# A change to a kernel

A Trainium2 kernel in raw Bass. Each change is traced through the code before it is run; then its result is given, and at the end why.

## The inputs

The reference program's inputs, by name, type and shape:

~~~text
L0_attn_a_x: float32 [4, 1024, 128]
L0_attn_a_cantor_coords: float32 [256]
L0_attn_a_Wq: float32 [128, 128]
L0_attn_a_Wk: float32 [128, 128]
L0_attn_a_Wv: float32 [128, 128]
L0_attn_a_Wo: float32 [128, 128]
L0_attn_a_bo: float32 [128]
L0_attn_b_Wq: float32 [128, 128]
L0_attn_b_bq: float32 [128]
L0_attn_b_Wk: float32 [128, 128]
L0_attn_b_bk: float32 [128]
L0_attn_b_Wv: float32 [128, 128]
L0_attn_b_bv: float32 [128]
L0_attn_b_Wo: float32 [128, 128]
L0_attn_b_bo: float32 [128]
L0_ffn_gate_w: float32 [128, 8]
L0_ffn_w1: float32 [8, 128, 512]
L0_ffn_w2: float32 [8, 512, 128]
~~~

## The kernel

This version passes the check below. Parts that the changes do not touch are left out, as marked.

~~~python
from contextlib import ExitStack
import numpy as np
import concourse.bass as bass
from concourse import mybir
F32 = mybir.dt.float32
BF16 = mybir.dt.bfloat16
U16 = mybir.dt.uint16
U32 = mybir.dt.uint32
I32 = mybir.dt.int32
ALU = mybir.AluOpType
ACT = mybir.ActivationFunctionType
AX_X = mybir.AxisListType.X
P = 128
B, S, C = 4, 1024, 128
H, D = 16, 8
J, G = 4, 4
ROWS = P // J
TB = S // P
TT = B * TB
QB = 64
NBLK = S // QB
# ... lines 22 to 24 left out
KEYS_A = 2 * QB
QH = 32
KEYS_H = QH + WIN
NG = 8
KEYS_B = QB + NG
EXT_B = NBLK * KEYS_B
GLOBALS = [int(v) for v in np.linspace(0, S - 1, NG).astype(np.int64)]
E, F = 8, 512
FC = F // P
# ... lines 34 to 39 stand in the diff
assert ST % LOT == 0
LOTS = ST // LOT
HB = NBLK // 2
HKEYS = 576
# ... lines 44 to 52 left out
RING = 3
# ... lines 54 to 59 left out
    return (np.ascontiguousarray(a, dtype=np.float32).view(np.uint32) >> 16).astype(np.uint16)
def constants():
# ... lines 62 to 79 left out
    stack = np.zeros((P, G), np.float32)
    stack[np.arange(P), (np.arange(P) // D) % G] = 1
    sums = np.broadcast_to(np.repeat(np.eye(G), D, axis=1).reshape(1, G * ROWS), (P, G * ROWS))
# ... lines 83 to 90 stand in the diff
class Signal:
    def __init__(self, ctx, nc, name, events, by=1):
        self.sem = ctx.enter_context(nc.semaphore(name))
# ... lines 94 to 98 left out
        self.engine, self.reached = engine, {}
    def wait_ge(self, signal, value):
        if self.reached.get(signal, 0) < value:
            self.engine.wait_ge(signal.sem, value)
            self.reached[signal] = value
def order(step):
# ... lines 105 to 107 left out
    def route(l, u):
        stages = []
        for b in range(u * B // U, (u + 1) * B // U):
            stages += [*(("moments", "f", l, b, h) for h in range(2)), *(("norm", "f", l, b, h) for h in range(4))]
        for c in range(UT // 4):
            stages += [("fturn", l, u, c), ("gates", l, u, c), ("tops", l, u, c)]
# ... lines 114 to 119 stand in the diff
        first, second = PAIRS[ring[0] % 3], PAIRS[(ring[0] + 1) % 3]
        ring[0] += 2
        return (*first, *second)
    def attention(l):
        n_tiles = B * TB
        beside = {}
# ... lines 126 to 169 left out
        for c, (p, slot) in enumerate((((11, "V"), (12, "V"), (18, "V"), (19, "V")),
                                       ((11, "M"), (12, "M"), (19, "M"), (20, "M")))[l]):
# ... lines 172 to 205 left out
        assert not beside
    def experts(l, early, late):
        step("load", l, 0, 0, None)
# ... lines 209 to 215 stand in the diff
                while done[i] < len(stages) and done[i] < len(stages) * (m - 1 - start) / within:
                    step(*stages[done[i]], (6, 7))
                    done[i] += 1
            if m < n_tiles:
                step("own_w1", *at(m), None)
# ... lines 221 to 232 stand in the diff
    experts(0, [*route(0, 1), ("scatter", 0, 1, 0, UT)], combine(0, 0) + prepare(1, 0))
    attention(1)
    experts(1, [*route(1, 1), ("scatter", 1, 1, 0, UT)], combine(1, 0))
    for stage in combine(1, 1):
# ... lines 237 to 240 left out
    if kind in ("keys", "queries", "values_in", "output", "gscore"):
        return [5]
    if kind in ("score", "exps"):
# ... lines 244 to 248 left out
    if kind in ("gquery", "fturn", "fold", "gturn", "gout"):
# ... lines 250 to 262 left out
def build(nc, x_in, w_a, bo_a, w_b, bo_b, b_cols_in, gate_w, w1, w2, masks_in, shifts_in, table_in, out):
    with ExitStack() as ctx:
        def sb(name, shape, dt=F32):
            return ctx.enter_context(nc.sbuf_tensor(name, shape, dt))
# ... lines 267 to 276 left out
        on = sb("on", [P, DEEP, P])
# ... lines 278 to 281 left out
        b_nat = sb("b_nat", [P, 2, C])
        b_cols = sb("b_cols", [P, 3])
        gate = sb("gate", [P, E])
# ... lines 285 to 291 stand in the diff
        veps = sb("veps", [P, TB])
        rstd = sb("rstd", [P, TB])
        shift = sb("shift", [P, TB])
        gq = sb("gq", [P, NG])
        gbd = sb("gbd", [P, H, NG])
        gp = sb("gp", [P, S])
        gs = sb("gs", [P, 4])
        turned = sb("turned", [P, NBLK * P])
        gpT = turned[:].rearrange("p (n q) -> p n q", q=P)
# ... lines 301 to 307 stand in the diff
        topi = sb("topi", [P, UT, 8], U32)
        topf = sb("topf", [P, UT, TOP])
# ... lines 310 to 312 left out
        wtop = sb("wtop", [P, U, TOP, UT, 1])
        hot = sb("hot", [P, TOP, UT, E])
        both = sb("both", [P, UT, E])
        whole = sb("whole", [P, UT, E])
        upto = sb("upto", [P, UT, E])
        rank = sb("rank", [P, UT, E])
        ones = sb("ones", [P, P])
        n_int = sb("n_int", [P, 2, E], U32)
# ... lines 321 to 341 stand in the diff
        shift_rows = (masks[:, 3 * P:4 * P], 2), (masks[:, 4 * P:5 * P], 2 + NG + 1)
        eye = table[:, 0:P]
# ... lines 344 to 353 stand in the diff
                           [list(whole_vz.ap[0]), [VZ, n * J], [ROWS, G], [1, D]])
        def vz_strip(part, blk, j):
            return bass.AP(vz[:].tensor, ((part * HB + blk) * J + j) * VZ, [list(vz[:].ap[0]), [ROWS, G], [1, D]])
        own_head = head_of.rearrange("p (h o) -> p h o", o=1).broadcast_to([P, H, NG])
        w1_flat = w1_sb[:].rearrange("c e f -> c (e f)")
        w2_flat = w2_sb[:].rearrange("f e k c -> f (e k c)")
# ... lines 360 to 370 stand in the diff
            return u * ST + n
        def tile_at(m):
            return m // ST, m % ST
# ... lines 374 to 378 left out
        stages, nth, fills, riding = [], {}, [0] * 8, set()
        def note(kind, *rest):
            key, bks = rest[:-1], rest[-1]
# ... lines 382 to 390 left out
        def fill(kind, *key, j=0):
            return nth[kind, key, j]
# ... lines 393 to 399 left out
        def events(kind):
            return [s[1:] for s in stages if s[0] == kind]
        def signal(name, its_events, by=1):
            return Signal(ctx, nc, name, its_events, by)
        full = [signal(f"full{i}", range(fills[i])) for i in range(8)]
        free = [signal(f"free{i}", range(fills[i])) for i in range(8)]
# ... lines 406 to 408 left out
        got_bo = [signal(f"got_bo{l}", [0], 16) for l in range(2)]
        got_w1, got_w2 = signal("got_w1", [0], 16), signal("got_w2", [0], 16)
# ... lines 411 to 417 stand in the diff
        centred = signal("centred", [key[:-1] for key in events("norm") if key[-1] == 0])
        normed = signal("normed", [(*key[:-1], t) for key in events("norm") for t in range(2 * key[-1], 2 * key[-1] + 2)])
        norms = [key[:-1] for key in events("norm") if key[-1] == 0]
# ... lines 421 to 435 left out
        ridden = signal("ridden", [s for s in stages if (s[0], s[1:]) in riding])
        routing = signal("routing", [(*key, what) for key in events("weigh") for what in ROUTING])
        wexp_done = signal("wexp_done", events("weigh"))
# ... lines 439 to 451 stand in the diff
                if kind in parts:
                    parts[kind](*rest)
            return step
# ... lines 455 to 476 left out
        def group_before(l, b, u, back=1):
# ... lines 478 to 483 left out
        def sync_program(engine):
            sp = Engine(engine)
            nc.sync.dma_start(x[:, 0:TB, :], x_dram[0]).then_inc(got_x[0].sem, 16)
            nc.sync.dma_start(table[:], table_in).then_inc(got_table.sem, 16)
# ... lines 488 to 493 left out
            def rows(l, b, u, bks):
                sp.wait_ge(negated, negated[l, b, u, "low"])
                sp.wait_ge(got_shifts, 16)
                before = attention_before(l, b)
                if before:
                    e_bk, e_n = fill("exps", *before, u * TG + TG - 1, j=J - 1)
                    sp.wait_ge(full[e_bk], e_n + 1)
                columns = slice(u * TG * BANK, (u + 1) * TG * BANK)
                for part in range(2):
                    strips = shifts[part:P:ROWS, columns].rearrange("j (r n) -> j r n", n=P)
                    for i in range(P // ROWS):
                        nc.sync.dma_start(strips[:, :, i * ROWS:(i + 1) * ROWS],
                                          neg[i * ROWS:i * ROWS + 4 * J, u % 2, part, :]).then_inc(row_in[u % 2].sem, 16)
            def load(l, u, lot, bks):
# ... lines 508 to 522 stand in the diff
                bk, nf = fill("second", l, u, n)
                sp.wait_ge(free[bk], nf + 1)
                if l:
                    for t in range(UT - 4, UT):
# ... lines 527 to 532 stand in the diff
                at = u * UT + t
# ... lines 534 to 540 stand in the diff
            mm, transpose = nc.tensor.matmul, nc.tensor.transpose
            def turn(l, b, c, bks):
                bk, n = fill("turn", l, b, c)
# ... lines 544 to 549 left out
            def keys(l, b, h, i, bks):
                bk, n = fill("keys", l, b, h, i)
                at, width = h * (S // 2, HKEYS)[l] + 512 * i, (512, HKEYS - 512)[i]
# ... lines 553 to 557 left out
            def queries(l, b, h, bks):
# ... lines 559 to 562 left out
            def score(l, b, t, bks):
# ... lines 564 to 577 left out
                for h in range(4):
                    blk = 2 * t + h // 2
                    part, cols = keys_of(l, blk)
                    first = cols.start + (QH * (h % 2) if l == 0 else 0)
# ... lines 582 to 587 left out
            def values_in(l, b, h, c, bks):
                n_keys, step = (KEYS_A, KEYS_B)[l], (QB, KEYS_B)[l]
# ... lines 590 to 597 left out
            def exps(l, b, t, bks):
                u = t // TG
                shift, n_rows = shift_rows[l]
# ... lines 601 to 616 left out
                for h in range(2):
                    blk = 2 * t + h
                    part, first = keys_of(l, blk)[0], keys_of(l, blk)[1].start
# ... lines 620 to 664 left out
            def fold(l, bks):
# ... lines 666 to 669 left out
                mm(bank[bk][:, 0:C], rden[:], w_attn[1][:, 3, :], start=True, stop=True).then_inc(full[bk].sem, 1)
# ... lines 671 to 688 left out
            def gturn(l, b, c, bks):
# ... lines 690 to 711 left out
            def fturn(l, u, c, bks):
                bk, n = fill("fturn", l, u, c)
# ... lines 714 to 720 stand in the diff
                ride, at = rides("gates", l, u, c)
                t_bk, t_n = fill("fturn", l, u, c)
# ... lines 723 to 730 left out
            def count(l, u, bks):
# ... lines 732 to 735 left out
                for j, counter in enumerate((ones[:], before)):
                    bk, n = fill("count", l, u, j=j)
                    first = at + (j * UT * E if ride else 0)
# ... lines 739 to 743 left out
            def xturn(l, u, n, bks):
                lot, r = n // LOT, (u * LOTS + n // LOT) % 2
# ... lines 746 to 752 stand in the diff
                second_weights[l, u, n] = nc.tensor.value_load(owner[0:1, u, n:n + 1], min_val=0, max_val=(E - 1) * F)
                m = nth_tile(u, n)
                bk, nf = fill("first", l, u, n)
# ... lines 756 to 758 left out
                pe.wait_ge(free[bk], nf)
# ... lines 760 to 763 left out
            def second(l, u, n, bks):
                weights = w2_flat[:, bass.DynSlice(second_weights.pop((l, u, n)), F)]
                bk, nf = fill("second", l, u, n)
                h_bk, h_n = fill("first", l, u, n)
                pe.wait_ge(free[h_bk], h_n + 1)
                pe.wait_ge(got_w2, 16)
                pe.wait_ge(free[bk], nf)
                for k in range(FC):
                    ins = mm(bank[bk][:, 0:C], hidT[:, nth_tile(u, n) % 2, k * P:(k + 1) * P], weights[:, k * C:(k + 1) * C],
                             start=k == 0, stop=k == FC - 1)
                ins.then_inc(full[bk].sem, 1)
# ... lines 775 to 779 left out
        def vector_program(engine):
            dve = Engine(engine)
            copy, ts, tt = nc.vector.tensor_copy, nc.vector.tensor_scalar, nc.vector.tensor_tensor
            stt, scan = nc.vector.scalar_tensor_tensor, nc.vector.tensor_tensor_scan
            nc.vector.memset(ones[:], 1.0).then_inc(made.sem, 1)
# ... lines 785 to 790 stand in the diff
                dve.wait_ge(*x_ready(l, b, h, site == "f"))
                tiles = range(4 * h, 4 * h + 4)
# ... lines 793 to 799 left out
                if h:
                    dve.wait_ge(measured, measured[site, l, b, h, "agg"])
                    ts(veps[:], mv[:, :, 1], EPS, None, ALU.add).then_inc(measured.sem, 1)
            def norm(site, l, b, h, bks):
# ... lines 804 to 809 left out
                stt(out=shift[:], in0=mv[:, :, 0], scalar=-1.0, in1=rstd[:], op0=ALU.mult, op1=ALU.mult).then_inc(
                    centred.sem, 1)
            def edges(l, b, bks):
# ... lines 813 to 815 left out
                if l == 0:
                    ends = ext[:, b % 2, :]
                    copy(ends[:, 0:PAD], ends[:, PAD:PAD + 1].broadcast_to([P, PAD]))
                    copy(ends[:, PAD + S:EXT_A], ends[:, PAD + S - 1:PAD + S].broadcast_to([P, PAD])).then_inc(edged.sem, 1)
# ... lines 820 to 825 left out
            def keys(l, b, h, i, bks):
                bk, n = fill("keys", l, b, h, i)
                width = (512, HKEYS - 512)[i]
# ... lines 829 to 834 left out
                ts(kk[:, h, 512 * i:512 * i + width], bank[bk][:, 0:width], b_cols[:, 1:2] if l else no_bias, None,
                   ALU.add).then_inc(free[bk].sem, 1)
            def score(l, b, t, bks):
                u = t // TG
                if group_before(l, b, u, 2):
                    dve.wait_ge(negated, negated[(*group_before(l, b, u, 2), "turned")])
# ... lines 841 to 843 left out
            def maxima(l, b, t, strips):
                n_keys, u = (KEYS_H, KEYS_B)[l], t // TG
                for j in strips:
                    bk, n = fill("score", l, b, t, j=j)
                    dve.wait_ge(full[bk], n + 1)
                    nc.vector.reduce_max(mx[:, u % 2, 4 * j:4 * j + 4],
                                         bank[bk][:, 0:4 * n_keys].rearrange("p (h k) -> p h k", h=4),
                                         AX_X).then_inc(free[bk].sem, 1)
            def rows(l, b, u, bks):
# ... lines 853 to 861 left out
                dve.wait_ge(negated, negated[l, b, u, "turned"])
                ts(neg[:, u % 2, 0, :], turned_mx[:, u % 2, :], -1.0, None, ALU.mult).then_inc(negated.sem, 1)
# ... lines 864 to 866 left out
            def sums(l, b, t, bks):
# ... lines 868 to 878 left out
                tt(on[:, t, :], bank[bk][:, 0:P], rden[:], ALU.mult).then_inc(free[bk].sem, 1)
# ... lines 880 to 903 left out
            def gquery_(l, b, bks):
# ... lines 905 to 914 left out
                tt(gbd[:], gq[:].rearrange("p (o n) -> p o n", o=1).broadcast_to([P, H, NG]), own_head,
                   ALU.mult).then_inc(gquery.sem, 1)
            def gmax_(l, b, bks):
                bk, n = fill("gscore", l, b, 1)
                dve.wait_ge(free[bk], n + 1)
                nc.vector.reduce_max(gs[:, 0:1], gp[:], AX_X).then_inc(gmax.sem, 1)
                dve.wait_ge(gmax, gmax[l, b, "max"])
                ts(gs[:, 1:2], gs[:, 0:1], -SCALE, None, ALU.mult).then_inc(gmax.sem, 1)
# ... lines 923 to 925 left out
            def gout_(l, b, bks):
# ... lines 927 to 931 left out
                stt(out=gsel[:], in0=bank[bk][:, 0:ROWS].rearrange("p (g d) -> p g d", g=G), scalar=gs[:, 3:4],
                    in1=own_group, op0=ALU.mult, op1=ALU.mult).then_inc(free[bk].sem, 1)
# ... lines 934 to 936 left out
                dve.wait_ge(gout_done, gout_done[l, b, "turned"])
                nc.vector.reduce_sum(gout[:, b % 2, :], gselT[:].rearrange("p g n -> p n g"), AX_X).then_inc(gout_done.sem, 1)
            def gates(l, u, c, bks):
# ... lines 940 to 943 left out
                copy(logits[:, 4 * c:4 * c + 4, :], bank[bk][:, at:at + 4 * E].rearrange("p (t n) -> p t n", t=4)).then_inc(
# ... lines 945 to 954 left out
            def weigh(l, u, bks):
                dve.wait_ge(topped, topped[l, u, UT // 4 - 1, "topi"])
                copy(topf[:], topi[:, :, 0:TOP]).then_inc(routing.sem, 1)
                tt(wdif[:], top[:, :, 1:2], top[:, :, 0:1], ALU.subtract).then_inc(routing.sem, 1)
# ... lines 959 to 964 left out
                tt(both[:], hot[:, 0], hot[:, 1], ALU.add).then_inc(routing.sem, 1)
            def weights(l, u, bks):
                dve.wait_ge(wexp_done, wexp_done[l, u])
                ts(wsum[:], wexp[:], 1.0, None, ALU.add).then_inc(routing.sem, 1)
                dve.wait_ge(routing, routing[l, u, "wsum"])
                nc.vector.reciprocal(wtop[:, u, 0], wsum[:]).then_inc(routing.sem, 1)
                dve.wait_ge(routing, routing[l, u, "wtop0"])
                tt(wtop[:, u, 1], wexp[:], wtop[:, u, 0], ALU.mult).then_inc(routing.sem, 1)
            def count(l, u, bks):
                ride, at = rides("count", l, u)
                for j, counts in enumerate((whole, rank)):
                    bk, n = fill("count", l, u, j=j)
                    first = at + (j * UT * E if ride else 0)
# ... lines 978 to 983 left out
            def tiles(l, u, bks):
# ... lines 985 to 989 left out
                tt(rank[:], rank[:], upto[:], ALU.add).then_inc(routing.sem, 1)
                dve.wait_ge(routing, routing[l, u, "rank1"])
                tt(rank[:], rank[:], whole[:], ALU.subtract).then_inc(routing.sem, 1)
                ts(n_int[:, 0], upto[:, UT - 1, :], P - 1.0, None, ALU.add).then_inc(routing.sem, 1)
                dve.wait_ge(routing, routing[l, u, "tiles1"])
                ts(n_int[:, 1], n_int[:, 0], P.bit_length() - 1, None, ALU.logical_shift_right).then_inc(routing.sem, 1)
                dve.wait_ge(routing, routing[l, u, "tiles2"])
                copy(n_flt[:, 0], n_int[:, 1]).then_inc(routing.sem, 1)
                dve.wait_ge(routing, routing[l, u, "tiles3"])
                scan(n_flt[:, 1], ones[:, 0:E], n_flt[:, 0], 0.0, ALU.mult, ALU.add).then_inc(routing.sem, 1)
                dve.wait_ge(routing, routing[l, u, "tiles4"])
                tt(n_flt[:, 2], n_flt[:, 1], n_flt[:, 0], ALU.subtract).then_inc(routing.sem, 1)
                dve.wait_ge(routing, routing[l, u, "tiles5"])
                stt(out=rank[:], in0=n_flt[:, 2:3, :].broadcast_to([P, UT, E]), scalar=float(P), in1=rank[:],
                    op0=ALU.mult, op1=ALU.add).then_inc(routing.sem, 1)
            def slots(l, u, bks):
                dve.wait_ge(routing, routing[l, u, "rank3"])
                for i in range(TOP):
                    if i:
                        dve.wait_ge(routing, routing[l, u, f"slot{i - 1}"])
                    tt(hit[:], hot[:, i], rank[:], ALU.mult).then_inc(routing.sem, 1)
                    dve.wait_ge(routing, routing[l, u, f"own{i}"])
                    nc.vector.reduce_sum(slot_f[:, i, :], hit[:], AX_X).then_inc(routing.sem, 1)
                dve.wait_ge(routing, routing[l, u, f"slot{TOP - 1}"])
                if l:
# ... lines 1015 to 1020 stand in the diff
                dve.wait_ge(routing, routing[l, u, "owner1"])
                nc.vector.reduce_sum(owner_f[:, 0, :], passed[:], AX_X).then_inc(routing.sem, 1)
                dve.wait_ge(routing, routing[l, u, "owner2"])
                ts(owner_f[:, 1, :], owner_f[:, 0, :], E - 1.0, float(F), ALU.min, ALU.mult).then_inc(routing.sem, 1)
# ... lines 1025 to 1028 left out
                copy(owner[:, u, :], owner_f[:, 1, :]).then_inc(routing.sem, 1)
            def own_w1(l, u, n, bks):
# ... lines 1031 to 1033 left out
                if m < AHEAD:
                    dve.wait_ge(*values_read(l, B - 1, TB - 1))
                else:
                    bk, nf = fill("first", l, *tile_at(m - AHEAD))
                    dve.wait_ge(full[bk], nf + 1)
                offset = nc.vector.value_load(owner[0:1, u, n:n + 1], min_val=0, max_val=(E - 1) * F)
                copy(w1_own[:, m % AHEAD, :], w1_flat[:, bass.DynSlice(offset, F)]).then_inc(w1_in.sem, 1)
            def second(l, u, n, bks):
                bk, nf = fill("second", l, u, n)
                dve.wait_ge(full[bk], nf + 1)
# ... lines 1044 to 1051 stand in the diff
                for i in range(TOP):
                    if i:
                        dve.wait_ge(added, added[l, u, t, i - 1])
                    stt(out=x[:, at, :], in0=got[:, t % 4, i, :], scalar=wtop[:, u, i, t], in1=x[:, at, :],
                        op0=ALU.mult, op1=ALU.add).then_inc(added.sem, 1)
            order(every({
                "moments": moments, "norm": norm, "edges": edges, "keys": keys, "score": score, "score2": score2, "rows": rows,
# ... lines 1059 to 1065 stand in the diff
            nc.scalar.dma_start(b_nat[:, 0, :], bo_a.broadcast_to([P, C])).then_inc(got_bo[0].sem, 16)
            nc.scalar.dma_start(gate[:], gate_w).then_inc(got_gate.sem, 16)
            nc.scalar.dma_start(w1_sb[:], w1.rearrange("e c f -> c e f")).then_inc(got_w1.sem, 16)
            nc.scalar.dma_start(w2_sb[:], w2.rearrange("e (k f) c -> f e k c", f=P)).then_inc(got_w2.sem, 16)
            nc.scalar.dma_start(w_attn[1][:], w_b.rearrange("m c e -> c m e")).then_inc(got_w[1].sem, 16)
            nc.scalar.dma_start(b_nat[:, 1, :], bo_b.broadcast_to([P, C])).then_inc(got_bo[1].sem, 16)
# ... lines 1072 to 1079 stand in the diff
                first = 0
                if site == "a":
                    to = xn
# ... lines 1083 to 1086 left out
                else:
                    to, first = fxn, b * TB % UT
                    u = b * TB // UT
                    if (l, u) != (0, 0):
# ... lines 1091 to 1097 stand in the diff
                act.wait_ge(full[bk], n + 1)
                before = (l, b - 2) if b > 1 else (l - 1, B - 2 + b) if l else None
# ... lines 1100 to 1103 left out
                copy(ext_body(l, b, c), bank[bk][:].rearrange("p (n q) -> p n q", q=QB)).then_inc(free[bk].sem, 1)
            def queries(l, b, h, bks):
# ... lines 1106 to 1112 left out
                activation(q_nat[:], bank[bk][:], ACT.Identity, bias=b_cols[:, 0:1] if l else no_bias).then_inc(free[bk].sem, 1)
            def values_in(l, b, h, c, bks):
# ... lines 1115 to 1118 left out
                if at >= RING:
                    was = at - RING
                    act.wait_ge(*values_read(was // 2 // B, was // 2 % B, was % 2 * 4 + 3))
                copy(vz_data(n_keys, at % RING, 4 * c, 4),
                     bank[bk][0:n_keys, :].rearrange("p (n g d) -> p n g d", g=G, d=D)).then_inc(free[bk].sem, 1)
# ... lines 1124 to 1131 left out
            def gscore(l, b, h, bks):
# ... lines 1133 to 1138 left out
                copy(gp[:, 512 * h:512 * h + 512], bank[bk][:]).then_inc(free[bk].sem, 1)
            def gmax_(l, b, bks):
                act.wait_ge(gmax, gmax[l, b, "shift"])
# ... lines 1142 to 1144 left out
                activation(gp[:], gp[:], ACT.Exp, bias=gs[:, 1:2], scale=SCALE, accum_out=gs[:, 2:3]).then_inc(gexp.sem, 1)
            def gturn(l, b, c, bks):
# ... lines 1147 to 1153 stand in the diff
                bk, n = fill("fturn", l, u, c)
                act.wait_ge(full[bk], n + 1)
                before = (l, u, c - 1) if c else (l, u - 1, UT // 4 - 1) if u else (l - 1, U - 1, UT // 4 - 1)
# ... lines 1157 to 1159 left out
                copy(gT[:], bank[bk][:]).then_inc(free[bk].sem, 1)
# ... lines 1161 to 1163 left out
            def xturn(l, u, n, bks):
                m = nth_tile(u, n)
                bk, nf = fill("xturn", l, u, n)
                act.wait_ge(full[bk], nf + 1)
                if m >= 2:
                    f_bk, f_n = fill("first", l, *tile_at(m - 2))
                    act.wait_ge(full[f_bk], f_n + 1)
                copy(xsT[:, m % 2, :], bank[bk][:, 0:P]).then_inc(free[bk].sem, 1)
            def first(l, u, n, bks):
                m = nth_tile(u, n)
                bk, nf = fill("first", l, u, n)
                act.wait_ge(full[bk], nf + 1)
                if m >= 2:
                    s_bk, s_n = fill("second", l, *tile_at(m - 2))
# ... lines 1178 to 1182 left out
        def gpsimd_program(engine):
            pool = Engine(engine)
            nc.gpsimd.memset(vz[:].rearrange("p r n j c -> p (r n j c)"), 0.0).then_inc(blank.sem, 1)
            def moments(site, l, b, h, bks):
# ... lines 1187 to 1194 left out
            def queries(l, b, h, bks):
# ... lines 1196 to 1206 left out
            def bias(l, b, bks):
# ... lines 1208 to 1212 left out
                nc.gpsimd.tensor_tensor(x[:, b * TB:(b + 1) * TB, :], x[:, b * TB:(b + 1) * TB, :],
                                        b_nat[:, l:l + 1, :].broadcast_to([P, TB, C]), ALU.add).then_inc(biased.sem, 1)
# ... lines 1215 to 1221 stand in the diff
                        pool.wait_ge(loaded[r], loaded[r][0, u, lot])
# ... lines 1223 to 1230 stand in the diff
                    pool.wait_ge(stored[r], stored[r][l, u, lot])
                if t >= 4:
                    pool.wait_ge(added, added[l, u, t - 4, TOP - 1])
                elif (l, u) != (0, 0):
                    l0, u0 = (l, u - 1) if u else (l - 1, U - 1)
                    pool.wait_ge(added, added[l0, u0, UT - 4 + t, TOP - 1])
                for i in range(TOP):
                    nc.gpsimd.indirect_dma_start(
                        got[:, t % 4, i, :], None, ys_dram[u],
                        bass.IndirectOffsetOnAxis(slot[:, u, i, t:t + 1], 0)).then_inc(fetched[t % 4].sem, 16)
# ... lines 1241 to 1247 stand in the diff
        block.scalar(scalar_program)
        block.gpsimd(gpsimd_program)
def kernel(**inputs):
# ... lines 1251 to 1255 left out
    masks, shifts, table = constants()
# ... lines 1257 to 1278 left out
        args.append(nc.dram_tensor(name, arr.shape, mybir.dt.from_np(arr.dtype), kind="ExternalInput").ap())
# ... lines 1280 to 1282 left out
~~~

## The check

Each version is built for the chip and then run in the instruction-level simulator with its race detector on. The run must end, and the outputs must be finite and agree with the reference within bounds. A version can fail by a data race, a semaphore race, a deadlock, NaN or inf, wrong values, a read of memory that it has not written, or a refusal by the build. The simulator fills memory that was never written with NaN and refuses most reads of bytes that still belong to an earlier tile.

## Change 1, to the kernel above

~~~diff
--- before.py
+++ after.py
@@ -34,6 +34,7 @@
 U = 2
 UT = TT // U
 TOP = 2
+CW = C + 3 * TOP
 ST = UT * TOP + E - 1
 LOT = 3
 AHEAD = 3
@@ -83,8 +84,11 @@
     before = (np.arange(P)[:, None] < np.arange(P)[None, :]).astype(np.float32)
     slot_tiles = np.tile(np.arange(ST, dtype=np.float32), (P, 1))
     experts = np.tile(np.arange(E, dtype=np.float32), (P, 1))
+    p = np.arange(P, dtype=np.float32)[:, None]
+    own_slots = P * np.arange(ST, dtype=np.float32) + p + 1
+    returns = (P * (ST + 1 + np.arange(UT))[:, None] + P * UT * np.arange(TOP)).reshape(1, UT * TOP) + p
     table = np.concatenate([np.eye(P, dtype=np.float32), cols, heads, stack, experts, sums, before,
-                            slot_tiles], axis=1)
+                            slot_tiles, own_slots, returns], axis=1)
     return bf16_bits(masks), bf16_bits(shifts.reshape(P, -1)), np.ascontiguousarray(table.astype(np.float32))
 PAIRS = ((0, 1), (2, 3), (6, 7))
 RIDE = "ride"
@@ -114,6 +118,8 @@
         return [*stages, ("weigh", l, u), ("count", l, u), ("weights", l, u), ("tiles", l, u), ("slots", l, u),
                 ("owners", l, u)]
     def combine(l, u):
+        if (l, u) == (1, 1):
+            return [("back", l, u, q) for q in range(UT // 4)] + [("join", l, u, 4 * q + 3) for q in range(UT // 4)]
         return [("fetch", l, u, t) for t in range(3)] + [("add", l, u, t) for t in range(UT)]
     ring = [0]
     def pairs():
@@ -209,7 +215,7 @@
         if l == 0:
             step("fold", 1, (6, 7))
         n_tiles, at = U * ST, lambda m: (l, m // ST, m % ST)
-        beside = [(early, 0, ST // 2), (late, ST + 4, ST - 8)]
+        beside = [(early, 0, ST // 2), (late, ST + 4, ST - (8, -4)[l])]
         done = [0, 0]
         for m in range(n_tiles + 3):
             for i, (stages, start, within) in enumerate(beside):
@@ -221,12 +227,16 @@
             if 0 <= m - 1 < n_tiles:
                 if (m - 1) % LOT == 0 and m - 1 + LOT < n_tiles:
                     step("load", l, (m - 1 + LOT) // ST, (m - 1 + LOT) % ST // LOT, None)
+                if l == 1 and m - 1 >= ST and (m - 1) % LOT == 0:
+                    step("place", l, 1, (m - 1 - ST) // LOT, None)
                 step("xturn", *at(m - 1), None)
             if 0 <= m - 2 < n_tiles:
                 step("first", *at(m - 2), None)
             if 0 <= m - 3 < n_tiles:
                 step("second", *at(m - 3), None)
-        assert done == [len(early), len(late)]
+        assert done[0] == len(early)
+        for stage in late[done[1]:]:
+            step(*stage, (6, 7))
     for stage in prepare(0, 0):
         step(*stage, (6, 7))
     attention(0)
@@ -285,7 +295,7 @@
         w1_sb = sb("w1_sb", [P, E, F])
         w2_sb = sb("w2_sb", [P, E, FC, C])
         masks = sb("masks", [P, 5 * P], BF16)
-        table = sb("table", [P, P + 1 + H + G + E + G * ROWS + P + ST])
+        table = sb("table", [P, P + 1 + H + G + E + G * ROWS + P + 2 * ST + UT * TOP])
         power = sb("power", [P, TB])
         stats = sb("stats", [P, TB, 6])
         mv = sb("mv", [P, TB, 2])
@@ -301,7 +311,7 @@
         gsel = sb("gsel", [P, G, D])
         gselT = sb("gselT", [P, G, NG])
         gout = sb("gout", [P, 2, NG])
-        fxn = sb("fxn", [P, UT, C])
+        fxn = sb("fxn", [P, UT, CW])
         gT = sb("gT", [P, 4 * P])
         logits = sb("logits", [P, UT, E])
         top = sb("top", [P, UT, 8])
@@ -321,21 +331,27 @@
         n_flt = sb("n_flt", [P, 3, E])
         hit = sb("hit", [P, UT, E])
         slot_f = sb("slot_f", [P, TOP, UT])
+        mine = sb("mine", [P, LOT, TOP])
+        picked = sb("picked", [P, LOT, 2, TOP])
+        place = sb("place", [P, 2, LOT, 2])
+        place_u = sb("place_u", [P, 2, LOT], U32)
         slot = sb("slot", [P, U, TOP, UT], U32)
         passed = sb("passed", [1, ST, E])
         owner_f = sb("owner_f", [1, 2, ST])
         owner = sb("owner", [1, U, ST], I32)
         shared, at = pt[:].rearrange("p r j n -> p (r j n)"), 0
         tile_views = []
-        for n, r in ((LOT * C, 2), (P, 2), (F, AHEAD), (F, 2)):
+        for n, r in ((LOT * CW, 2), (P, 2), (F, AHEAD), (F, 2)):
             tile_views.append(shared[:, at:at + r * n].rearrange("p (r n) -> p r n", r=r))
             at += r * n
         xs, xsT, w1_own, hidT = tile_views
-        xs = xs.rearrange("p r (n c) -> p r n c", c=C)
+        xs = xs.rearrange("p r (n c) -> p r n c", c=CW)
         ys = sb("ys", [P, 2, LOT, C])
         got = sb("got", [P, 4, TOP, C])
-        xs_dram = [nc.dram_tensor(f"xs_dram{u}", (ST * P, C), F32, kind="Internal").ap() for u in range(U)]
+        width = (C, CW)
+        xs_dram = [nc.dram_tensor(f"xs_dram{u}", (ST * P, width[u]), F32, kind="Internal").ap() for u in range(U)]
         ys_dram = [nc.dram_tensor(f"ys_dram{u}", (ST * P, C), F32, kind="Internal").ap() for u in range(U)]
+        back_dram = nc.dram_tensor("back_dram", ((ST + 1 + TOP * UT) * P, C), F32, kind="Internal").ap()
         bank = [ctx.enter_context(nc.psum_tensor(f"bank{i}", [P, 512], F32)) for i in range(8)]
         windows = [masks[:, half * P:(half + 1) * P] for half in range(2)]
         query_rows = masks[:, 2 * P:3 * P]
@@ -344,10 +360,10 @@
         no_bias = table[:, P:P + 1]
         at = P + 1
         table_ap = []
-        for n in (H, G, E, G * ROWS, P, ST):
+        for n in (H, G, E, G * ROWS, P, ST, ST, UT * TOP):
             table_ap.append(table[:, at:at + n])
             at += n
-        head_of, stack_of, iota_e, stack_sums, before, iota_s = table_ap
+        head_of, stack_of, iota_e, stack_sums, before, iota_s, own_slots, returns = table_ap
         def vz_data(partitions, part, first, n):
             whole_vz = vz[0:partitions]
             return bass.AP(whole_vz.tensor, (part * HB + first) * J * VZ,
@@ -360,11 +376,15 @@
         x_dram = x_in.rearrange("b (t p) c -> b p t c", p=P)
         out_dram = out.rearrange("b (t p) c -> b p t c", p=P)
         n_zeros = NBLK * P
-        zero_parts = range(0, ST * C, n_zeros)
+        zero_parts = [range(0, ST * width[u], n_zeros) for u in range(U)]
         def ext_body(l, b, c):
             if l == 0:
                 return ext[:, b % 2, PAD + 512 * c:PAD + 512 * c + 512].rearrange("p (n q) -> p n q", q=QB)
             return ext[:, b % 2, :].rearrange("p (n k) -> p n k", k=KEYS_B)[:, 8 * c:8 * c + 8, 0:QB]
+        back_views = [got[:].rearrange("p r i c -> p (r i c)"), gp[:], turned[:, 0:S], turned[:, S:2 * S]]
+        back_views = [v.rearrange("p (i n) -> p i n", i=TOP) for v in back_views]
+        def goes_back(l, u):
+            return (l, u) == (1, 1)
         def tile_of(half, j):
             return pt[:, half, j, :].rearrange("p (h g q) -> p h g q", g=G, q=QH)
         def nth_tile(u, n):
@@ -411,7 +431,7 @@
         got_masks, got_shifts = signal("got_masks", [0], 16), signal("got_shifts", [0], 16)
         made = signal("made", ["ones", "zeros", "power", "edge", "mx"])
         blank = signal("blank", [0])
-        zeroed = [signal(f"zeroed{u}", zero_parts, 16) for u in range(U)]
+        zeroed = [signal(f"zeroed{u}", zero_parts[u], 16) for u in range(U)]
         measured = signal("measured", [(*key, what) for key in events("moments")
                                        for what in ("bn", "agg", "veps")[:2 + key[-1]]])
         scaled = signal("scaled", [key[:-1] for key in events("moments") if key[-1]])
@@ -439,13 +459,19 @@
         scattered = [signal(f"scattered{u}", [(l, u) for l in range(2)], 16 * UT * TOP) for u in range(U)]
         loaded = [signal(f"loaded{r}", [key for key in events("load") if (key[1] * LOTS + key[2]) % 2 == r], 16)
                   for r in range(2)]
+        tagged = signal("tagged", ["meta"], TOP + 1)
+        placed = signal("placed", [(*key, what) for key in events("place") for what in ("mine", "picked", "place", "rows")])
+        sent = [signal(f"sent{r}", [key for key in events("place") if (key[1] * LOTS + key[2]) % 2 == r], 16 * LOT)
+                for r in range(2)]
+        returned = [signal(f"returned{q}", [(1, 1)], 16 * TOP) for q in range(UT // 4)]
         w1_in = signal("w1_in", events("own_w1"))
         stored = [signal(f"stored{r}", [(*key[:2], key[2] // LOT) for key in events("second")
-                                        if key[2] % LOT == LOT - 1 and nth_tile(*key[1:]) // LOT % 2 == r], 16)
+                                        if not goes_back(*key[:2]) and key[2] % LOT == LOT - 1 and nth_tile(*key[1:]) // LOT % 2 == r], 16)
                   for r in range(2)]
-        fetched = [signal(f"fetched{r}", [(l, u, t) for l in range(2) for u in range(U) for t in range(UT) if t % 4 == r],
+        fetched = [signal(f"fetched{r}", [(l, u, t) for l in range(2) for u in range(U) for t in range(UT)
+                                          if t % 4 == r and not goes_back(l, u)],
                           16 * TOP) for r in range(4)]
-        added = signal("added", [(*key, i) for key in events("add") for i in range(TOP)])
+        added = signal("added", [(*key, i) for key in [s[1:] for s in stages if s[0] in ("add", "join")] for i in range(TOP)])
         written = signal("written", [(u, t) for u in range(U) for t in range(3, UT, 4)], 16)
         def every(parts):
             def step(kind, *rest):
@@ -508,15 +534,17 @@
                 xs_tiles = xs_dram[u].rearrange("(n p) c -> p n c", p=P)
                 nth = u * LOTS + lot
                 sp.wait_ge(scattered[u], scattered[u][l, u])
+                if goes_back(l, u) and lot >= 2:
+                    sp.wait_ge(placed, placed[l, u, lot - 2, "picked"])
                 if nth < 2:
                     sp.wait_ge(*values_read(l, B - 1, TB - 1))
                 else:
                     bk, n = fill("xturn", l, *tile_at((nth - 2) * LOT + LOT - 1))
                     sp.wait_ge(full[bk], n + 1)
-                nc.sync.dma_start(xs[:, nth % 2, :, :], xs_tiles[:, lot * LOT:(lot + 1) * LOT, :]).then_inc(
+                nc.sync.dma_start(xs[:, nth % 2, :, 0:width[u]], xs_tiles[:, lot * LOT:(lot + 1) * LOT, :]).then_inc(
                     loaded[nth % 2].sem, 16)
             def second(l, u, n, bks):
-                if n % LOT != LOT - 1:
+                if n % LOT != LOT - 1 or goes_back(l, u):
                     return
                 lot, r = n // LOT, (u * LOTS + n // LOT) % 2
                 ys_tiles = ys_dram[u].rearrange("(n p) c -> p n c", p=P)
@@ -527,6 +555,24 @@
                         sp.wait_ge(fetched[t % 4], fetched[t % 4][0, u, t])
                 nc.sync.dma_start(ys_tiles[:, lot * LOT:(lot + 1) * LOT, :], ys[:, r, :, :]).then_inc(
                     stored[r].sem, 16)
+            def back(l, u, q, bks):
+                for r in range(2):
+                    lot = LOTS - 1 - (u * LOTS + LOTS - 1 - r) % 2
+                    sp.wait_ge(sent[r], sent[r][l, u, lot])
+                if q == 0:
+                    for t in range(UT - 4, UT):
+                        sp.wait_ge(added, added[l, 0, t, TOP - 1])
+                elif q == 1:
+                    bk, n = fill("gturn", l, B - 1, NBLK // 4 - 1)
+                    sp.wait_ge(full[bk], n + 1)
+                else:
+                    bk, n = fill("gout", l, B - 1)
+                    sp.wait_ge(full[bk], n + 1)
+                for i in range(TOP):
+                    first = (ST + 1 + i * UT + 4 * q) * P
+                    nc.sync.dma_start(back_views[q][:, i, :].rearrange("p (t c) -> p t c", c=C),
+                                      back_dram[first:first + 4 * P, :].rearrange("(t p) c -> p t c", p=P)).then_inc(
+                        returned[q].sem, 16)
             def add(l, u, t, bks):
                 if l == 0 or t % 4 != 3:
                     return
@@ -534,7 +580,7 @@
                 b, tb = at // TB, at % TB
                 sp.wait_ge(added, added[l, u, t, TOP - 1])
                 nc.sync.dma_start(out_dram[b][:, tb - 3:tb + 1, :], x[:, at - 3:at + 1, :]).then_inc(written.sem, 16)
-            order(every({"rows": rows, "load": load, "second": second, "add": add}))
+            order(every({"rows": rows, "load": load, "second": second, "back": back, "add": add, "join": add}))
             sp.wait_ge(written, written[U - 1, UT - 1])
         def tensor_program(engine):
             pe = Engine(engine)
@@ -714,7 +760,7 @@
                 pe.wait_ge(free[bk], n)
                 for t in range(4 * c, 4 * c + 4):
                     pe.wait_ge(normed, normed["f", l, u * B // U + t // TB, t % TB])
-                    ins = transpose(bank[bk][:, (t % 4) * P:(t % 4 + 1) * P], fxn[:, t, :], eye)
+                    ins = transpose(bank[bk][:, (t % 4) * P:(t % 4 + 1) * P], fxn[:, t, 0:C], eye)
                 ins.then_inc(full[bk].sem, 1)
             def gates(l, u, c, bks):
                 bk, n = fill("gates", l, u, c)
@@ -746,7 +792,7 @@
                 bk, nf = fill("xturn", l, u, n)
                 pe.wait_ge(loaded[r], loaded[r][l, u, lot])
                 pe.wait_ge(free[bk], nf)
-                transpose(bank[bk][:, 0:P], xs[:, r, n % LOT, :], eye).then_inc(full[bk].sem, 1)
+                transpose(bank[bk][:, 0:P], xs[:, r, n % LOT, 0:C], eye).then_inc(full[bk].sem, 1)
             second_weights = {}
             def first(l, u, n, bks):
                 pe.wait_ge(routing, routing[l, u, "owned"])
@@ -785,6 +831,7 @@
             nc.vector.memset(turned[:], 0.0).then_inc(made.sem, 1)
             nc.vector.memset(power[:], -0.5).then_inc(made.sem, 1)
             nc.vector.memset(kk[:, :, HKEYS:KCOLS], 0.0).then_inc(made.sem, 1)
+            nc.vector.memset(fxn[:, :, C:CW], 0.0)
             nc.vector.memset(mx[:], 0.0).then_inc(made.sem, 1)
             dve.wait_ge(made, made["mx"])
             def moments(site, l, b, h, bks):
@@ -1015,6 +1062,28 @@
                     for t in range(UT - 4, UT):
                         dve.wait_ge(fetched[t % 4], fetched[t % 4][0, u, t])
                 copy(slot[:, u], slot_f[:]).then_inc(routing.sem, 1)
+                if goes_back(l, u):
+                    dve.wait_ge(routing, routing[l, u, "wtop1"])
+                    copy(fxn[:, :, C:C + TOP], returns.rearrange("p (t i) -> p t i", i=TOP)).then_inc(tagged.sem, 1)
+                    ts(fxn[:, :, C + TOP:C + 2 * TOP], slot_f[:].rearrange("p i t -> p t i"), 1.0, None, ALU.add).then_inc(
+                        tagged.sem, 1)
+                    copy(fxn[:, :, C + 2 * TOP:CW], wtop[:, u, :, :, 0].rearrange("p i t -> p t i")).then_inc(tagged.sem, 1)
+            def place_(l, u, lot, bks):
+                r = (u * LOTS + lot) % 2
+                dve.wait_ge(loaded[r], loaded[r][l, u, lot])
+                about = xs[:, r, :, C:CW].rearrange("p n (k i) -> p n k i", i=TOP)
+                tt(mine[:], about[:, :, 1, :], own_slots[:, lot * LOT:(lot + 1) * LOT].rearrange(
+                    "p (n o) -> p n o", o=1).broadcast_to([P, LOT, TOP]), ALU.is_equal).then_inc(placed.sem, 1)
+                dve.wait_ge(placed, placed[l, u, lot, "mine"])
+                for k in range(2):
+                    ins = tt(picked[:, :, k, :], about[:, :, 2 * k, :], mine[:], ALU.mult)
+                ins.then_inc(placed.sem, 1)
+                dve.wait_ge(placed, placed[l, u, lot, "picked"])
+                if lot >= 2:
+                    dve.wait_ge(sent[r], sent[r][l, u, lot - 2])
+                nc.vector.reduce_sum(place[:, r], picked[:], AX_X).then_inc(placed.sem, 1)
+                dve.wait_ge(placed, placed[l, u, lot, "place"])
+                tt(place_u[:, r, :], place[:, r, :, 0], own_slots[:, lot * LOT:(lot + 1) * LOT], ALU.max).then_inc(placed.sem, 1)
             def owners(l, u, bks):
                 tt(passed[:], iota_s[0:1, :].rearrange("p (s o) -> p s o", o=1).broadcast_to([1, ST, E]),
                    n_flt[0:1, 1:2, :].broadcast_to([1, ST, E]), ALU.is_ge).then_inc(routing.sem, 1)
@@ -1044,8 +1113,24 @@
                 nth = (l * U + u) * LOTS + n // LOT
                 if nth >= 2:
                     was = nth - 2
-                    dve.wait_ge(stored[nth % 2], stored[nth % 2][was // LOTS // U, was // LOTS % U, was % LOTS])
-                copy(ys[:, nth % 2, n % LOT, :], bank[bk][:, 0:C]).then_inc(free[bk].sem, 1)
+                    was = was // LOTS // U, was // LOTS % U, was % LOTS
+                    gone = sent if goes_back(*was[:2]) else stored
+                    dve.wait_ge(gone[nth % 2], gone[nth % 2][was])
+                if goes_back(l, u):
+                    dve.wait_ge(placed, placed[l, u, n // LOT, "place"])
+                    r = (u * LOTS + n // LOT) % 2
+                    ts(ys[:, nth % 2, n % LOT, :], bank[bk][:, 0:C], place[:, r, n % LOT, 1:2], None, ALU.mult).then_inc(
+                        free[bk].sem, 1)
+                else:
+                    copy(ys[:, nth % 2, n % LOT, :], bank[bk][:, 0:C]).then_inc(free[bk].sem, 1)
+            def join(l, u, t, bks):
+                q, at = t // 4, u * UT + t - 3
+                dve.wait_ge(returned[q], returned[q][l, u])
+                for i in range(TOP):
+                    if i:
+                        dve.wait_ge(added, added[l, u, t, i - 1])
+                    tt(x[:, at:at + 4, :], x[:, at:at + 4, :], back_views[q][:, i, :].rearrange("p (t c) -> p t c", c=C),
+                       ALU.add).then_inc(added.sem, 1)
             def add(l, u, t, bks):
                 at = u * UT + t
                 dve.wait_ge(fetched[t % 4], fetched[t % 4][l, u, t])
@@ -1059,7 +1144,7 @@
                 "sums": sums, "patch": patch, "output": output, "fold": fold, "gquery": gquery_, "gmax": gmax_,
                 "gpart": gpart_, "gout": gout_, "gates": gates, "tops": tops, "weigh": weigh, "weights": weights, "count": count, "tiles": tiles,
                 "slots": slots, "owners": owners, "own_w1": own_w1,
-                "second": second, "add": add}))
+                "place": place_, "second": second, "add": add, "join": join}))
         def scalar_program(engine):
             act = Engine(engine)
             copy, activation = nc.scalar.copy, nc.scalar.activation
@@ -1072,8 +1157,8 @@
             act.wait_ge(made, made["zeros"])
             for u in range(U):
                 slots_of = xs_dram[u].rearrange("(p n) c -> p (n c)", p=P)
-                for at in zero_parts:
-                    n = min(n_zeros, ST * C - at)
+                for at in zero_parts[u]:
+                    n = min(n_zeros, ST * width[u] - at)
                     nc.scalar.dma_start(slots_of[:, at:at + n], turned[:, 0:n]).then_inc(zeroed[u].sem, 16)
             def norm(site, l, b, h, bks):
                 act.wait_ge(centred, centred[site, l, b])
@@ -1091,7 +1176,7 @@
                         l0, u0 = (l, u - 1) if u else (l - 1, U - 1)
                         act.wait_ge(scattered[u0], scattered[u0][l0, u0])
                 for t in range(2 * h, 2 * h + 2):
-                    activation(to[:, first + t, :], x[:, b * TB + t, :], ACT.Identity, bias=shift[:, t:t + 1],
+                    activation(to[:, first + t, 0:C], x[:, b * TB + t, :], ACT.Identity, bias=shift[:, t:t + 1],
                                scale=rstd[:, t:t + 1]).then_inc(normed.sem, 1)
             def turn(l, b, c, bks):
                 bk, n = fill("turn", l, b, c)
@@ -1147,7 +1232,7 @@
                 bk, n = fill("gturn", l, b, c)
                 act.wait_ge(full[bk], n + 1)
                 for u0 in range(U):
-                    act.wait_ge(zeroed[u0], zeroed[u0][zero_parts[-1]])
+                    act.wait_ge(zeroed[u0], zeroed[u0][zero_parts[u0][-1]])
                 copy(gpT[0:QB, 4 * c:4 * c + 4, :], bank[bk][0:QB, :].rearrange("p (n q) -> p n q", q=P)).then_inc(
                     free[bk].sem, 1)
             def fturn(l, u, c, bks):
@@ -1215,7 +1300,9 @@
             def scatter(l, u, first, last, bks):
                 pool.wait_ge(normed, normed["f", l, (u + 1) * B // U - 1, TB - 1])
                 pool.wait_ge(routing, routing[l, u, "placed"])
-                pool.wait_ge(zeroed[u], zeroed[u][zero_parts[-1]])
+                if goes_back(l, u):
+                    pool.wait_ge(tagged, tagged["meta"])
+                pool.wait_ge(zeroed[u], zeroed[u][zero_parts[u][-1]])
                 if l:
                     for lot in (LOTS - 2, LOTS - 1):
                         r = (u * LOTS + lot) % 2
@@ -1223,8 +1310,19 @@
                 for t in range(first, last):
                     for i in range(TOP):
                         nc.gpsimd.indirect_dma_start(
-                            xs_dram[u], bass.IndirectOffsetOnAxis(slot[:, u, i, t:t + 1], 0), fxn[:, t, :],
+                            xs_dram[u], bass.IndirectOffsetOnAxis(slot[:, u, i, t:t + 1], 0), fxn[:, t, 0:width[u]],
                             None).then_inc(scattered[u].sem, 16)
+            def second(l, u, n, bks):
+                if not goes_back(l, u):
+                    return
+                lot, nth = n // LOT, (l * U + u) * LOTS + n // LOT
+                r = (u * LOTS + lot) % 2
+                bk, nf = fill("second", l, u, n)
+                pool.wait_ge(placed, placed[l, u, lot, "rows"])
+                pool.wait_ge(free[bk], nf + 1)
+                nc.gpsimd.indirect_dma_start(
+                    back_dram, bass.IndirectOffsetOnAxis(place_u[:, r, n % LOT:n % LOT + 1], 0), ys[:, nth % 2, n % LOT, :],
+                    None).then_inc(sent[r].sem, 16)
             def fetch(l, u, t, bks):
                 for lot in (LOTS - 2, LOTS - 1):
                     r = (u * LOTS + lot) % 2
@@ -1241,7 +1339,7 @@
             def add(l, u, t, bks):
                 if t + 3 < UT:
                     fetch(l, u, t + 3, bks)
-            order(every({"moments": moments, "queries": queries, "bias": bias, "scatter": scatter, "fetch": fetch, "add": add}))
+            order(every({"moments": moments, "queries": queries, "bias": bias, "scatter": scatter, "second": second, "fetch": fetch, "add": add}))
         block.sync(sync_program)
         block.tensor(tensor_program)
         block.vector(vector_program)
~~~

### Trace

1. Hunks in order.
- `CW = C + 3*TOP` = 134.
- Table gains `own_slots` (39 columns) and `returns` (32).
- `combine(1,1)` becomes four `back` and four `join` stages.
- The late window for l=1 becomes 43; leftover stages run after the loop; a `place` step is added.
- `fxn` is widened. New SBUF: `mine`, `picked`, `place`, `place_u`. The `xs` view is widened; `xs_dram[1]` is 134 wide; `back_dram` is new.
- `zero_parts` is per u. `back_views` alias got, gp and turned.
- Signals `tagged`, `placed`, `sent`, `returned` are new; `stored`, `fetched`, `added` are refiltered.
- SP: `load` gets a wait, `second` is skipped for (1,1), `back` is new. PE slices 0:C. DVE: memset, tags, `place_`, scaled `second`, `join`. ACT slices. Pool: wider scatter, indirect store.

2. Constants. UT=16, ST=39, LOTS=13. `table` order is slot_tiles, own_slots, returns, and `table_ap` ends with ST, ST, UT*TOP, the same order. The width adds 2*39+32, which matches. `returns` is 128*(40+t)+2048*i+p, t major, i minor, and is read as "p (t i)". Its maximum is 128*55+2048+127 = 9215; `back_dram` has 72*128 = 9216 rows. In bounds.

3. Tags. Can the three fields be read wrongly? Columns C+0..1 hold returns, C+2..3 hold slot_f+1, C+4..5 hold the weights; `about` is "(k i)", so k=0,1,2 fit. `own_slots` is 128n+p+1, and `load` puts row 128n+p at tile n, partition p, so equality picks exactly the i that owns the row. All integers are far below 2^24, so fp32 is exact. slot_f was waited for through `slot{TOP - 1}`, and wtop through "wtop1". `tagged` counts by TOP+1=3 and gets three increments.

4. Empty rows. What do they carry in layer 1? `zeroed[1]` clears 39*134 = 5226 elements per partition: parts 0, 2048, 4096, the last of 1130. Scatter (0,1) also writes 134 columns, whose last six come from `nc.vector.memset(fxn[:, :, C:CW], 0.0)`. ACT writes only 0:C. So a stale row has tag 0, and own_slots is at least 1: no match. `place` is then 0, weight 0, and `ALU.max` gives own_slots, 1..4992, below the least return 5120. All targets are distinct, so the rule on unique scatter indices holds.

5. That memset has no increment. Is it ordered? `made` still has its five events, so no count shifts. The next memset, of mx, increments and DVE waits for it; DVE is strict FIFO, and Pool's scatter waits on `routing`, incremented far later by DVE. The overwrite of the tags at (1,1) follows the wait on `fetched[t % 4][0, u, t]`; those fetches follow the stores, loads and scatters of (0,1), so the DMA reads of fxn are over. Scatter (1,0) reads only 0:128, disjoint.

6. Aliases in pt. 2*402+256+1536+1024 = 3620 columns; `tile_of` gives h*4*32, and the score loop has four h, so 512 per j and 4096 for two halves with J=4. It fits, though pt's own declaration is left out.

7. Place by hand. `place(lot)` stands at m-1 = 39+3*lot, since 39 divides by 3.
- Lot 0: DVE waits loaded[1], writes mine, waits, writes picked twice (k=0, 2k=2), reduces to [P,3,2], waits, writes place_u.
- Lot 6: before it reduces, it also waits sent for lot 4, whose last tile n=14 had its `second` stage at m=39+14+3=56; place(6) is at m=58. The increment comes from earlier stages.
- Lot 12: the same with lot 10.

The first picked write has no increment, but the second does, later on the same FIFO. WAR on mine and picked is closed by the previous lot's waits on "picked" and "place". place_u[r] is rewritten only after `sent[r]` of lot-2.

8. xs overwritten while DVE reads tags? `load` for lot L reuses the slot of L-2 and waits `placed[l, u, lot - 2, "picked"]`, with both reads done by then. Lots 0 and 1 displace (1,0,11) and (1,0,12), which have no place stage; the xturn wait covers them. Load L is staged at m-1 = 36+3L, place(L-2) at 33+3L: earlier, so no cycle.

9. ys and `sent`. For (1,1), nth=39+lot, r=(13+lot)%2: same parity. Lot 0: was=37 → (1,0,11), `stored[1]`, in the filtered list. Lot 2: was=39 → (1,1,0), `sent[1]`. Three DMAs give 48 per lot, as `16 * LOT`. Can increments of lot and lot-2 mix? Pool's DMAs of lot wait for "rows", after DVE's wait on sent of lot-2: no. Pool also waits `free[bk], nf + 1`, which DVE's write of ys raises. The scalar `place[:, r, n % LOT, 1:2]` is fp32 [P,1], waited by "place"; a single PSUM input is legal.

10. Back. u=1: r=0 gives lot 11, r=1 gives lot 12, the last of each parity, so all 39 stores have landed. Destinations: got is free once `added[1,0,12..15]` are reached; those adds are staged before, because the late leftovers (16 of 19 are done at m=80) run right after the loop. gp waits for the last gturn fill and turned for the last gout fill; PE finishes in program order. The bodies of gturn and gout are left out, but gp's transposes and gpT's products are what their stages name. Each view is [P,2,512]; source row (40+16i+4q)*128 equals `returns` for t=4q. Two DMAs give 32 = `16 * TOP`, and the join waits for all of it.

11. Join. t=3: at=16, x[:,16:20]; t=15: at=28, x[:,28:32]. SP's `add` for the same key computes at=19..31 and stores at-3:at+1, the same tiles. `added` lists add and join events in stage order, two each, and DVE increments two. The second i waits on the first. `written` has eight events, SP issues eight. ACT's reads of x for the norm precede scatter, hence the returns.

12. Other counts. `fetched` and `stored` omit only (1,1), which nobody fetches or stores; slots at l=1 asks for layer 0 keys. `assert done[0] == len(early)` holds as before. SBUF grows by about 0.8 KiB; the total cannot be formed. The function giving banks to kinds is partly left out; `back` and `join` go the path that `fetch` and `add` used.

13. Weighing. No count, index or ordering fault was found. The riskiest new access is the SP return into got, gp and turned together with the read of `back_dram`; the line that closes it is `sp.wait_ge(sent[r], sent[r][l, u, lot])`, with the added, gturn and gout waits after it. For xs it is the wait on "picked". The forecast is that the version passes, with residual doubt over hidden lines and space.

Verdict before the run: it passes the check (chance of passing: 84 in 100).

### Result

The version passed the check. It also gave the right result on a Trainium2 chip.

## Why change 1 passed

A near version failed with a data race:

~~~text
RaceCondition: Single-core race (core 0)
WRITE(back_dram) without proper synchronization with prior op WRITE(back_dram) that updates sent1 to 304, but this WRITE only waited on sent1 >= 288. Both are SDMA packets (numbered per (queue, engine) ring, over the whole run, in the order their producers registered them): prior is packet #260 on SWDGE queue 0 (qPoolDynamic) engine 0; current is packet #261 on SWDGE queue 0 (qPoolDynamic) engine 0: same ring (engine 0), but no packet from #260 up to (not including) #261 carries DMB or WB, and a bit on the later packet itself orders nothing before it. Remedy: DMB or WB on the earlier packet (o [cut]
[cut]
~~~

From that version to this one (the hunks that bear on the fault; 2 others are left out):

~~~diff
--- before.py
+++ after.py
@@ -87,7 +87,7 @@
     p = np.arange(P, dtype=np.float32)[:, None]
     own_slots = P * np.arange(ST, dtype=np.float32) + p + 1
-    returns = (P * (1 + np.arange(UT))[:, None] + P * UT * np.arange(TOP)).reshape(1, UT * TOP) + p
+    returns = (P * (ST + 1 + np.arange(UT))[:, None] + P * UT * np.arange(TOP)).reshape(1, UT * TOP) + p
     table = np.concatenate([np.eye(P, dtype=np.float32), cols, heads, stack, experts, sums, before,
-                            slot_tiles, own_slots, returns, p], axis=1)
+                            slot_tiles, own_slots, returns], axis=1)
     return bf16_bits(masks), bf16_bits(shifts.reshape(P, -1)), np.ascontiguousarray(table.astype(np.float32))
 PAIRS = ((0, 1), (2, 3), (6, 7))
@@ -352,5 +352,5 @@
         xs_dram = [nc.dram_tensor(f"xs_dram{u}", (ST * P, width[u]), F32, kind="Internal").ap() for u in range(U)]
         ys_dram = [nc.dram_tensor(f"ys_dram{u}", (ST * P, C), F32, kind="Internal").ap() for u in range(U)]
-        back_dram = nc.dram_tensor("back_dram", (P + TOP * UT * P, C), F32, kind="Internal").ap()
+        back_dram = nc.dram_tensor("back_dram", ((ST + 1 + TOP * UT) * P, C), F32, kind="Internal").ap()
         bank = [ctx.enter_context(nc.psum_tensor(f"bank{i}", [P, 512], F32)) for i in range(8)]
         windows = [masks[:, half * P:(half + 1) * P] for half in range(2)]
@@ -570,5 +570,5 @@
                     sp.wait_ge(full[bk], n + 1)
                 for i in range(TOP):
-                    first = P + (i * UT + 4 * q) * P
+                    first = (ST + 1 + i * UT + 4 * q) * P
                     nc.sync.dma_start(back_views[q][:, i, :].rearrange("p (t c) -> p t c", c=C),
                                       back_dram[first:first + 4 * P, :].rearrange("(t p) c -> p t c", p=P)).then_inc(
@@ -1084,5 +1084,5 @@
                 nc.vector.reduce_sum(place[:, r], picked[:], AX_X).then_inc(placed.sem, 1)
                 dve.wait_ge(placed, placed[l, u, lot, "place"])
-                ts(place_u[:, r, :], place[:, r, :, 0], iota_p, None, ALU.max).then_inc(placed.sem, 1)
+                tt(place_u[:, r, :], place[:, r, :, 0], own_slots[:, lot * LOT:(lot + 1) * LOT], ALU.max).then_inc(placed.sem, 1)
             def owners(l, u, bks):
                 tt(passed[:], iota_s[0:1, :].rearrange("p (s o) -> p s o", o=1).broadcast_to([1, ST, E]),
~~~

Each tile of the last unit leaves by its own indirect DMA into `back_dram`, and rows without a token need somewhere to go. The stores of one lot have no wait between them on each other, only `placed`, `free` and the earlier `sent`. So no two may name one row. This is kept by `tt(place_u[:, r, :], place[:, r, :, 0], own_slots[...], ALU.max)`: an empty row has place 0 and gets 128n+p+1, from 1 to 4992, different for every tile, while real returns start at 5120.

The near version took `ts(place_u[:, r, :], place[:, r, :, 0], iota_p, None, ALU.max)`, so every tile's empty row on partition p went to row p. Its message names two writes of `back_dram`: the prior raises `sent1` to 304, the current waited only for 288. With 48 per lot, 288 is the six even lots 0 to 10, and 304 is the first store of lot 12, tile 36. The current write is likely tile 37. The message says that neither packet order on the ring nor a wait orders them. The Trainium skill's DMA page agrees that writes through one engine are unordered without the completion semaphore. The moved `returns`, the larger `back_dram` and the `first` of `back` make room for the separate rows.

The trace in hindsight. Step 4 decided it: it bounded own_slots by 4992 and the returns by 5120 and found all targets distinct. It drew on the rule for repeated indices within one DMA; the near run shows that distinctness between DMAs is what matters here, and the same numbers cover both. Step 6 rested on the left-out declaration of `pt`, step 10 on the unseen bodies of `gturn` and `gout`, step 12 on unseen bank code and an unformed space total. The passing build settles space; the simulator run reports no race in the aliases, and the chip run gave the right result.

To carry over. When several scatters in flight share a DRAM destination, check that filler rows too get a different target in every DMA, not only within one, unless a completion wait separates the DMAs.
